# A change to a kernel

A Trainium2 kernel in raw Bass. Each change is traced through the code before it is run; then its result is given, and at the end why.

## The inputs

The reference program's inputs, by name, type and shape:

~~~text
x: float32 [128, 64, 512]
cond_2048: float32 [128, 512]
L0_cond_coupling: float32 [512, 512]
L0_cond_bias: float32 [512]
L1_cond_W_emb: float32 [512, 1024]
L1_cond_b_emb: float32 [1024]
L1_cond_g_norm: float32 [512]
L1_cond_W_qkv: float32 [512, 1536]
L1_cond_g_q: float32 [32]
L1_cond_g_k: float32 [32]
L1_cond_W_out: float32 [512, 512]
~~~

## The kernel

This version passes the check below. Parts that the changes do not touch are left out, as marked.

~~~python
from contextlib import ExitStack
import numpy as np
import concourse.bass as bass
from concourse import mybir
F32 = mybir.dt.float32
F32R = mybir.dt.float32r
I32 = mybir.dt.int32
ALU = mybir.AluOpType
ACT = mybir.ActivationFunctionType
AX = mybir.AxisListType
P = 128
DT, EPSILON, ALPHA, BETA, CLAMP = 0.01, 0.08, 0.7, 0.8, 20.0
HEADS, EPS = 16, 1e-6
STAGES = 4
P_SHIFT = ALPHA / BETA
def rk4_weights():
    q1, q2, q3, q4, p, drive = np.eye(6)
    half = 0.5 * DT
    def dp(q, p_stage):
        return EPSILON * (q - BETA * p_stage)
    p2 = p + half * dp(q1, p)
    p3 = p + half * dp(q2, p2)
# ... lines 23 to 29 left out
    ]
    step = [half, half, DT, DT / 6.0]
    return step, [[float(v) for v in b] for b in base], [float(v) for v in p_next]
def fhn_attention_kernel(nc, x, cond, coupling, bias, w_emb, b_emb, g_norm, w_qkv, g_q, g_k, w_out, out):
    B, T, N = x.shape
    C = N // P
    D = N // HEADS
    HG = P // D
    G = HEADS // HG
    HP = HEADS // 2
    PAIRS = B * T // P
    assert B == P and 2 * T == P and C * P == N and G == C
    A_STEP, BASE, P_NEXT = rk4_weights()
    Q1, Q2, Q3, Q4, PP, DR = range(6)
    NEWTON_STEPS = 3
    ROOT_OPS = 4 + 3 * NEWTON_STEPS
    COMBOS = 9
    x1_scratch = nc.dram_tensor("x1_scratch", (B, T, N), F32, kind="Internal").ap()
    qk_scratch = nc.dram_tensor("qk_scratch", (B, T, 2 * N), F32, kind="Internal").ap()
    v_scratch = nc.dram_tensor("v_scratch", (B, 2, T, N), F32, kind="Internal").ap()
    with ExitStack() as ctx:
        def sb(name, shape, dt=F32):
            return ctx.enter_context(nc.sbuf_tensor(name, shape, dt))
        def sem(name):
            return ctx.enter_context(nc.semaphore(name))
        psum = ctx.enter_context(nc.psum_tensor("psum", [P, 8, 512], F32))
# ... lines 56 to 76 left out
        wout_lo = sb("wout_lo", [P, C, N], F32R)
        q = [sb(f"q{s + 1}", [P, N]) for s in range(STAGES)]
        p_state = sb("p_state", [P, N])
        p_sum = sb("p_sum", [P, N])
        qraw = sb("qraw", [P, N])
        b_term = sb("b_term", [P, N])
        tanh_hi = sb("tanh_hi", [P, N], F32R)
# ... lines 84 to 86 left out
        drive_s = [sb(f"drive_s{n}", [P, N]) for n in range(3)]
        q1_s = [sb(f"q1_s{s}", [P, N]) for s in range(STAGES)]
        base_all = sb("base_all", [P, STAGES * N])
        base = [base_all[:, s * N:(s + 1) * N] for s in range(STAGES)]
        p_s3 = sb("p_s3", [P, N])
        p_s = [base[0], base[1], base[2], p_s3[:, :], p_sum[:, :]]
        x1 = sb("x1", [P, N])
        sq_dump = condT[:, :, :].rearrange("p c n -> p (c n)")
# ... lines 95 to 117 left out
        PT = base_all[:, 0:2 * N].rearrange("p (h n) -> p h n", h=HP)
# ... lines 119 to 122 left out
        QT = sb("QT", [P, G, P])
# ... lines 124 to 135 left out
        bias_ready, gqk_ready, gqk_step = sem("bias_ready"), sem("gqk_ready"), sem("gqk_step")
        q_ready, qT_ready, tanh_hi_ready, tanh_ready, tanh_lo_ready, coupled = (
            sem(n) for n in ("q_ready", "qT_ready", "tanh_hi_ready", "tanh_ready", "tanh_lo_ready", "coupled"))
        sq_ready, cube_ready, b_ready, combos = sem("sq_ready"), sem("cube_ready"), sem("b_ready"), sem("combos")
        drive_ready, drive_s_ready, p_s_ready, q1_s_ready = (
            sem(n) for n in ("drive_ready", "drive_s_ready", "p_s_ready", "q1_s_ready"))
        pd_ready, base_ready, p_sum_ready, qk_copied = sem("pd_ready"), sem("base_ready"), sem("p_sum_ready"), sem("qk_copied")
        x_loaded = [sem(f"x_loaded{k}") for k in range(2)]
        x1_ready, x1_stored, sumsq_ready, rms_ready, xg_ready, xn_ready, xnT_ready = (
# ... lines 145 to 161 left out
        def rows(t):
            return bass.ds(t, 1)
        block = ctx.enter_context(nc.Block())
        @block.sync
        def _(sp):
# ... lines 167 to 181 left out
            def load_x(t, k):
                sp.wait_ge(x1_ready, t - 1)
                sp.dma_start(x_in[k][:, :], x[:, rows(t), :].rearrange("b o n -> b (o n)")).then_inc(x_loaded[k], 16)
            def store_x1(t):
                sp.wait_ge(x1_ready, t + 1)
                sp.dma_start(x1_scratch[:, rows(t), :].rearrange("b o n -> b (o n)"), x1[:, :]).then_inc(x1_stored, 16)
            def store_qk(t):
                sp.wait_ge(qk_copied, t + 1)
                sp.dma_start(qk_scratch[:, rows(t), :].rearrange("b o n -> b (o n)"), qk_row[:, :]).then_inc(qk_stored, 16)
            def store_v(t):
                sp.wait_ge(v_ready, t + 1)
                sp.dma_start(v_scratch[:, :, rows(t), :].rearrange("b e o n -> b e (o n)"), v_row[:, :, :]).then_inc(v_stored, 16)
            def step(t, k, ahead=True):
                if ahead:
                    load_x(t + 1, 1 - k)
                store_x1(t - 1)
                store_qk(t - 2)
                store_v(t - 2)
            load_x(2, 0)
            store_x1(0)
            with sp.Fori(1, T // 2 - 1) as m:
                for k in range(2):
                    step(m * 2 + k, k)
            step(T - 2, 0)
            step(T - 1, 1, ahead=False)
            store_x1(T - 1)
            for t in (T - 2, T - 1):
# ... lines 209 to 217 left out
            def tile_of(a, i):
                return a[bass.ds(i, 1)]
            def load_qk(i, k):
                sp.dma_start(qk_in[k], tile_of(qk_tok, i).rearrange("o p n -> (o p) n")).then_inc(qk_loaded[k], 16)
            def load_vx(i, k):
                sp.dma_start(v_in[k], tile_of(v_tok, i).rearrange("o p b n -> (o p) b n")).then_inc(v_loaded[k], 16)
                sp.dma_start(x1_in[k][:, :], tile_of(x1_tok, i).rearrange("o p n -> (o p) n")).then_inc(x1_loaded[k], 16)
            def store_y(i, k):
                sp.wait_ge(y_ready, i + 1)
                sp.dma_start(tile_of(y_tok, i).rearrange("o p n -> (o p) n"), y_row[k]).then_inc(y_stored[k], 16)
            def refill_qk(i, k):
                sp.wait_ge(qkn_ready, i - 1)
                load_qk(i, k)
# ... lines 231 to 235 left out
            def steady(i, k, qk=True, store=True):
                if qk:
                    refill_qk(i + 4, k)
                if store:
                    sp.wait_ge(O_ready, i)
                    sp.wait_ge(resid_ready, i)
                load_vx(i + 1, 1 - k)
                if store:
                    store_y(i - 1, 1 - k)
# ... lines 245 to 249 left out
            for i in range(PAIRS - 4, PAIRS - 1):
                steady(i, i % 2, qk=False)
            store_y(PAIRS - 2, 0)
            store_y(PAIRS - 1, 1)
            for k in range(2):
                sp.wait_ge(y_stored[k], 16 * (PAIRS // 2))
        @block.tensor
        def _(pe):
            def couple(n):
                for c in range(C):
                    if c == 0:
                        pe.wait_ge(tanh_hi_ready, n + 1)
                    pe.matmul(ps_couple, tanh_hi[:, c * P:(c + 1) * P], couple_hi[:, c, :], start=(c == 0), stop=False)
                for c in range(C):
                    pe.matmul(ps_couple, tanh_hi[:, c * P:(c + 1) * P], couple_lo[:, c, :], start=False, stop=False)
                for c in range(C):
                    if c == 0:
                        pe.wait_ge(tanh_lo_ready, n + 1)
                    mm = pe.matmul(ps_couple, tanh_lo[:, c * P:(c + 1) * P], couple_hi[:, c, :], start=False, stop=(c == C - 1))
                mm.then_inc(coupled, 1)
            def transpose_q(n, src):
                pe.wait_ge(q_ready, n + 1)
                for c in range(C):
                    mm = pe.transpose(ps_qT[:, c * P:(c + 1) * P], src[:, c * P:(c + 1) * P], ident[:, :])
                mm.then_inc(qT_ready, 1)
            PRODUCTS = [(a, w, c) for a, w in ((xnT_hi, wqkv_hi), (xnT_hi, wqkv_lo), (xnT_lo, wqkv_hi)) for c in range(C)]
            def project(t, lo, hi):
                for j in range(lo, hi):
                    part, r = divmod(j, len(PRODUCTS))
                    a, w, c = PRODUCTS[r]
                    if j == 0:
                        pe.wait_ge(xnT_lo_ready, t + 1)
                        if not (isinstance(t, int) and t == 0):
                            pe.wait_ge(qk_copied, t)
                    if r == 0 and part == 2 and not (isinstance(t, int) and t == 0):
                        pe.wait_ge(v_ready, t)
                    mm = pe.matmul(ps_qkv[part], a[:, c, :], w[:, c, part * N:(part + 1) * N],
                                   start=(r == 0), stop=(r == len(PRODUCTS) - 1))
                    if r == len(PRODUCTS) - 1:
                        mm.then_inc(qkv_done, 1)
            def transpose_xn(t):
                pe.wait_ge(xn_ready, t + 1)
                for c in range(C):
                    mm = pe.transpose(ps_xnT[:, c * P:(c + 1) * P], xn[:, c * P:(c + 1) * P], ident[:, :])
                mm.then_inc(xnT_ready, 1)
            pe.wait_ge(ident_ready, 1)
            pe.wait_ge(couple_in, 16)
            for c in range(C):
                for g in range(C):
                    mm = pe.transpose(psum[:, c, g * P:(g + 1) * P], coupling_nat[:, g, c * P:(c + 1) * P], ident[:, :])
                mm.then_inc(coupT_ready, 1)
            pe.wait_ge(cond_in, 16)
            for c in range(C):
                mm = pe.transpose(psum[:, 4, c * P:(c + 1) * P], q[1][:, c * P:(c + 1) * P], ident[:, :])
            mm.then_inc(condT_done, 1)
            pe.wait_ge(wemb_in, 16)
            pe.wait_ge(condT_copied, 1)
            for half in range(2):
                for c in range(C):
                    mm = pe.matmul(psum[:, 5 + half, :], condT[:, c, :], wemb_nat[:, c, half * N:(half + 1) * N],
                                   start=(c == 0), stop=(c == C - 1))
                mm.then_inc(emb_done, 1)
            pe.wait_ge(coup_split, C)
            transpose_q(0, q[0])
            def step(t, stages_ahead, fill_two, fill_one):
                n = t * STAGES
                for s in range(STAGES):
                    couple(n + s)
                    old = fill_two and s < 2
                    new = fill_one and s >= 2
                    lo = 18 + 9 * s if old else 9 * (s - 2)
                    tt = t - 2 if old else t - 1
                    if old or new:
                        project(tt, lo, lo + 4)
                    if s < STAGES - 1 or stages_ahead:
                        transpose_q(n + s + 1, q[(s + 1) % STAGES])
                    if old or new:
                        project(tt, lo + 4, lo + 9)
                    if s == 1 and fill_one:
                        transpose_xn(t - 1)
            pe.wait_ge(emb_read, 2)
            step(0, True, False, False)
            pe.wait_ge(wqkv_split, 1)
            step(1, True, False, True)
            with pe.Fori(1, T // 2 - 1) as m:
                for k in range(2):
                    step(m * 2 + k, True, True, True)
            step(T - 2, True, True, True)
            step(T - 1, False, True, True)
            project(T - 2, 18, 36)
            transpose_xn(T - 1)
            project(T - 1, 0, 36)
            def transpose_qk(i):
                pe.wait_ge(qkn_ready, i + 1)
                for g in range(G):
                    pe.transpose(ps_QT[:, g * P:(g + 1) * P], qk_norm[:, g * P:(g + 1) * P], ident[:, :])
                for g in range(G):
                    mm = pe.transpose(ps_KT[:, g * P:(g + 1) * P], qk_norm[:, N + g * P:N + (g + 1) * P], ident[:, :])
                mm.then_inc(QKT_ready, 1)
            def scores(i):
                pe.wait_ge(QT_copied, i + 1)
                pe.wait_ge(KT_copied, i + 1)
                for g in range(G):
                    for b in range(2):
                        mm = pe.matmul(ps_S[b * T:(b + 1) * T, g * HG * T:(g + 1) * HG * T],
                                       QT[:, g, b * T:(b + 1) * T],
                                       KT_diag[:, g, b, :, :].rearrange("p h k -> p (h k)"), start=True, stop=True)
                    if g % (G // 2) == G // 2 - 1:
                        mm.then_inc(S_ready, 1)
            def transpose_probs(i):
                pe.wait_ge(probs_ready, 2 * i + 2)
                for hp in range(HP):
                    mm = pe.transpose(ps_PT[:, hp * P:(hp + 1) * P],
                                      probs[:, 2 * hp:2 * hp + 2, :].rearrange("p h k -> p (h k)"), ident[:, :])
                mm.then_inc(PT_ready, 1)
            def attend(i, k, m, first):
                if not first:
                    pe.wait_ge(oT_lo_ready, i)
                pe.wait_ge(PT_copied, i + 1)
                pe.wait_ge(v_loaded[k], 16 * m + 16)
                for hp in range(HP):
                    for b in range(2):
                        mm = pe.matmul(ps_O[b * T:(b + 1) * T, hp * 2 * D:(hp + 1) * 2 * D],
                                       PT[:, hp, b * T:(b + 1) * T], v_in[k][:, b, hp * 2 * D:(hp + 1) * 2 * D],
                                       start=True, stop=True)
                mm.then_inc(O_ready, 1)
            def transpose_o(i):
                pe.wait_ge(o_ready, i + 1)
                for c in range(C):
                    mm = pe.transpose(ps_O[:, c * P:(c + 1) * P], o_row[:, c * P:(c + 1) * P], ident[:, :])
                mm.then_inc(oT_ready, 1)
            def project_out(i, fresh=False):
                if not fresh:
                    pe.wait_ge(y_ready, i)
                for j, (a, w) in enumerate(((oT_hi, wout_hi), (oT_hi, wout_lo), (oT_lo, wout_hi))):
                    if j == 0:
                        pe.wait_ge(oT_hi_ready, i + 1)
                    if j == 2:
                        pe.wait_ge(oT_lo_ready, i + 1)
                    for c in range(C):
                        mm = pe.matmul(ps_Y, a[:, c, :], w[:, c, :], start=(j == 0 and c == 0), stop=(j == 2 and c == C - 1))
                mm.then_inc(Y_ready, 1)
            def pair(i, k, m, first=False, fresh=False, score=True, qk=True):
                if score:
                    scores(i + 1)
                attend(i, k, m, first)
                if qk:
                    transpose_qk(i + 2)
                if not first:
                    project_out(i - 1, fresh)
                transpose_o(i)
                if score:
                    transpose_probs(i + 1)
# ... lines 403 to 413 left out
                    pair(m * 2 + k, k, m)
            pair(PAIRS - 2, 0, PAIRS // 2 - 1, qk=False)
            pair(PAIRS - 1, 1, PAIRS // 2 - 1, score=False, qk=False)
            project_out(PAIRS - 1)
        @block.scalar
        def _(act):
            def square_q(n, src):
                act.wait_ge(q_ready, n + 1)
                act.activation(ps_cube, src, ACT.Square).then_inc(sq_ready, 1)
            def tanh(n):
                act.wait_ge(qT_ready, n + 1)
                act.activation(tanh_hi[:, :], ps_qT, ACT.Tanh).then_inc(tanh_hi_ready, 1)
                act.activation(ps_tanh, ps_qT, ACT.Tanh).then_inc(tanh_ready, 1)
            def scale_drive(t, first=False):
                act.wait_ge(drive_ready, t + 1)
                if not first:
                    act.wait_ge(pd_ready, 4 * t)
                for n, f in enumerate((BASE[0][DR], BASE[2][DR], BASE[3][DR])):
                    o = act.activation(drive_s[n][:, :], drive[:, :], ACT.Copy, scale=f)
                o.then_inc(drive_s_ready, 1)
            def scale_p(t, first=False):
                act.wait_ge(combos, COMBOS * t - 2 if not first else 1)
                if not first:
                    act.wait_ge(pd_ready, 4 * t)
                for dst, w in zip(p_s, [BASE[s][PP] for s in range(STAGES)] + [P_NEXT[PP]]):
                    act.activation(dst, p_state[:, :], ACT.Copy, scale=w).then_inc(p_s_ready, 1)
            def scale_q1(t, first=False):
                if not first:
                    act.wait_ge(base_ready, 4 * t)
                for dst, w in zip(q1_s, (BASE[1][Q1], BASE[2][Q1], P_NEXT[Q1], BASE[3][Q1])):
                    act.activation(dst[:, :], q[0][:, :], ACT.Copy, scale=w).then_inc(q1_s_ready, 1)
            def square_x1(t):
                act.wait_ge(x1_ready, t + 1)
                act.activation(sq_dump, x1[:, :], ACT.Square, accum_out=sumsq[:, :]).then_inc(sumsq_ready, 1)
            def copy_qk(t, first=False):
                act.wait_ge(qkv_done, 3 * t + 2)
                if not first:
                    act.wait_ge(qk_stored, 16 * t)
                act.activation(qk_row[:, :], psum[:, 5:7, :].rearrange("p a n -> p (a n)"), ACT.Copy).then_inc(qk_copied, 1)
            def split_xnT(t):
                act.wait_ge(xnT_ready, t + 1)
                act.activation(xnT_hi[:, :, :].rearrange("p c n -> p (c n)"), ps_xnT, ACT.Copy).then_inc(xnT_hi_ready, 1)
            def copy_v(t, first=False):
                act.wait_ge(qkv_done, 3 * t + 3)
                if not first:
                    act.wait_ge(v_stored, 16 * t)
                else:
                    act.wait_ge(zeros_ready, 1)
                v = ps_qkv[2].rearrange("p (h e d) -> p h e d", e=2, d=D)
                for e in range(2):
                    o = act.activation(v_row[:, e, :].rearrange("p (h e d) -> p h e d", e=2, d=D)[:, :, e, :],
                                       v[:, :, e, :], ACT.Copy)
                o.then_inc(v_ready, 1)
            for c in range(C):
                act.wait_ge(coupT_ready, c + 1)
                act.activation(couple_hi[:, c, :], psum[:, c, :], ACT.Copy).then_inc(coup_hi_ready, 1)
            act.wait_ge(condT_done, 1)
            act.activation(condT[:, :, :].rearrange("p c n -> p (c n)"), psum[:, 4, :], ACT.Copy).then_inc(condT_copied, 1)
            act.wait_ge(coup_split, C)
            scale_p(0, first=True)
            scale_drive(0, first=True)
            def step(t, last, fill_two, fill_one, two_first=False, first=False):
                n = t * STAGES
                square_q(n, q[0][:, :])
                tanh(n)
                if fill_one:
                    square_x1(t - 1)
                scale_q1(t, first)
                square_q(n + 1, q[1][:, :])
                tanh(n + 1)
                if fill_two:
                    copy_qk(t - 2, two_first)
                square_q(n + 2, q[2][:, :])
                tanh(n + 2)
                if fill_one:
                    split_xnT(t - 1)
                if not last:
                    scale_drive(t + 1)
                if fill_two:
                    copy_v(t - 2, two_first)
                square_q(n + 3, q[3][:, :])
                tanh(n + 3)
                if not last:
                    scale_p(t + 1)
            step(0, False, False, False, first=True)
            act.wait_ge(wqkv_in, 16)
            for c in range(C):
                for part in range(3):
                    o = act.activation(wqkv_hi[:, c, part * N:(part + 1) * N], wqkv_nat[:, c, part * N:(part + 1) * N], ACT.Copy)
                o.then_inc(wqkv_hi_ready, 1)
            step(1, False, False, True)
            act.wait_ge(wout_in, 16)
            for c in range(C):
                o = act.activation(wout_hi[:, c, :], wout_f32[:, c, :], ACT.Copy)
            o.then_inc(wout_hi_ready, 1)
            step(2, False, True, True, two_first=True)
            step(3, False, True, True)
            with act.Fori(2, T // 2 - 1) as m:
                for k in range(2):
                    step(m * 2 + k, False, True, True)
            step(T - 2, False, True, True)
            step(T - 1, True, True, True)
            square_x1(T - 1)
            copy_qk(T - 2)
# ... lines 518 to 521 left out
            def copy_KT(i):
                act.wait_ge(QKT_ready, i + 1)
                for h in range(HG):
                    r = slice(h * D, (h + 1) * D)
                    o = act.activation(KT_diag[r, :, :, h, :], ps_KT[r, :].rearrange("p (g b k) -> p g b k", g=G, b=2), ACT.Copy)
                o.then_inc(KT_copied, 1)
            def scale_QT(i):
                act.activation(QT[:, :, :].rearrange("p g n -> p (g n)"), ps_QT, ACT.Copy, scale=gqk_col[:, 0:1]).then_inc(QT_copied, 1)
            def square_qk(i, k, m, first=False):
                act.wait_ge(qk_loaded[k], 16 * m + 16)
                if not first:
                    act.wait_ge(qk_sum_ready, i)
                act.activation(qk_sq, qk_in[k], ACT.Square).then_inc(qk_sq_ready, 1)
            def exp(i, first=False):
                if not first:
                    act.wait_ge(PT_ready, i)
                    act.wait_ge(sum_ready, i)
                for half in range(2):
                    h = slice(half * HP, (half + 1) * HP)
                    act.wait_ge(shifted_ready, 2 * i + half + 1)
                    act.activation(probs[:, h, :], shifted[:, h, :], ACT.Exp).then_inc(probs_ready, 1)
            def copy_PT(i):
                act.wait_ge(PT_ready, i + 1)
                act.activation(base_all[:, 0:2 * N], ps_PT, ACT.Copy).then_inc(PT_copied, 1)
            def split_oT(i):
                act.wait_ge(oT_ready, i + 1)
                act.activation(oT_hi[:, :, :].rearrange("p c n -> p (c n)"), ps_O, ACT.Copy).then_inc(oT_hi_ready, 1)
            def pair(i, k, m, score=True, qk=True, square=True):
                if score:
                    exp(i + 1)
                if qk:
                    copy_KT(i + 2)
                    scale_QT(i + 2)
                if square:
                    square_qk(i + 4, k, m + 2)
                split_oT(i)
                if score:
                    copy_PT(i + 1)
# ... lines 560 to 581 left out
        def _(dve):
            stt = dve.scalar_tensor_tensor
            def cube(n, src):
                dve.wait_ge(sq_ready, n + 1)
                stt(ps_cube, ps_cube, -3.0, src, ALU.add, ALU.mult).then_inc(cube_ready, 1)
            def tanh_split(n):
                dve.wait_ge(tanh_ready, n + 1)
                dve.tensor_tensor(tanh_lo[:, :], ps_tanh, tanh_hi[:, :].bitcast(F32), ALU.subtract).then_inc(tanh_lo_ready, 1)
            def b_of(n, s):
                dve.wait_ge(cube_ready, n + 1)
                stt(b_term[:, :], ps_cube, -A_STEP[s] / 3.0, base[s][:, :], ALU.mult, ALU.add).then_inc(b_ready, 1)
            def combine(dst, src, w, add):
                return stt(dst[:, :], src[:, :], w, add[:, :], ALU.mult, ALU.add)
            def next_q(n, s, dst, done):
                dve.wait_ge(b_ready, n + 1)
                dve.wait_ge(coupled, n + 1)
                stt(dst[:, :], ps_couple, A_STEP[s], b_term[:, :], ALU.mult, ALU.add).then_inc(done, 1)
            def norm_x(t):
                dve.wait_ge(rms_ready, t + 1)
                stt(xg[:, :], x1[:, :], rms[:, 0:1], gs_row[:, :], ALU.mult, ALU.mult).then_inc(xg_ready, 1)
            def split_xnT(t):
                dve.wait_ge(xnT_hi_ready, t + 1)
                flat = "p c n -> p (c n)"
                dve.tensor_tensor(xnT_lo[:, :, :].rearrange(flat), ps_xnT, xnT_hi[:, :, :].bitcast(F32).rearrange(flat),
                                  ALU.subtract).then_inc(xnT_lo_ready, 1)
            dve.wait_ge(cond_in, 16)
            dve.tensor_copy(q[0][:, :], q[1][:, :]).then_inc(q_ready, 1)
            dve.tensor_scalar(p_state[:, :], q[1][:, :], -P_SHIFT, None, ALU.add).then_inc(combos, 1)
            dve.wait_ge(rows_in, 48)
            dve.tensor_scalar(bias_row[:, :], bias_row[:, :], -P_SHIFT, None, ALU.add).then_inc(bias_ready, 1)
            for c in range(C):
                dve.wait_ge(coup_hi_ready, c + 1)
                dve.tensor_tensor(couple_lo[:, c, :], psum[:, c, :], couple_hi[:, c, :].bitcast(F32), ALU.subtract).then_inc(coup_split, 1)
            dve.wait_ge(emb_done, 2)
            dve.tensor_tensor(shift_row[:, :], psum[:, 6, :], emb_bias[:, N:2 * N], ALU.add).then_inc(emb_read, 1)
            dve.tensor_tensor(emb_bias[:, 0:N], psum[:, 5, :], emb_bias[:, 0:N], ALU.add).then_inc(emb_read, 1)
            dve.wait_ge(emb_read, 2)
            stt(gs_row[:, :], emb_bias[:, 0:N], 1.0, gs_row[:, :], ALU.add, ALU.mult).then_inc(emb_step, 1)
            dve.wait_ge(emb_step, 1)
            dve.tensor_scalar(gs_row[:, :], gs_row[:, :], float(np.sqrt(N)), None, ALU.mult).then_inc(emb_step, 1)
            dve.wait_ge(gcols_in, 16 * 2 * HG)
            dve.tensor_tensor(gqk_col[:, :], gq_col[:, :], gk_col[:, :], ALU.mult).then_inc(gqk_step, 1)
            dve.wait_ge(gqk_step, 1)
            dve.tensor_scalar(gqk_col[:, :], gqk_col[:, :], float(D) * float(D) ** -0.5, None, ALU.mult).then_inc(gqk_ready, 1)
            dve.wait_ge(emb_step, 2)
            def step(t, fill_one):
                n = t * STAGES
                c0 = COMBOS * t + 1
                cube(n, q[0][:, :])
                tanh_split(n)
                dve.wait_ge(base_ready, 4 * t + 1)
                b_of(n, 0)
                next_q(n, 0, q[1], q_ready)
                if fill_one:
                    norm_x(t - 1)
                cube(n + 1, q[1][:, :])
                tanh_split(n + 1)
                dve.wait_ge(base_ready, 4 * t + 2)
                b_of(n + 1, 1)
                dve.wait_ge(base_ready, 4 * t + 3)
                combine(base[2], q[1], BASE[2][Q2], base[2]).then_inc(combos, 1)
                next_q(n + 1, 1, q[2], q_ready)
                dve.wait_ge(p_sum_ready, t + 1)
                combine(p_sum, q[1], P_NEXT[Q2], p_sum).then_inc(combos, 1)
                cube(n + 2, q[2][:, :])
                dve.wait_ge(combos, c0 + 2)
                combine(p_sum, q[2], P_NEXT[Q3], p_sum).then_inc(combos, 1)
                tanh_split(n + 2)
                dve.wait_ge(combos, c0 + 1)
                b_of(n + 2, 2)
                if fill_one:
                    split_xnT(t - 1)
                dve.wait_ge(base_ready, 4 * t + 4)
                combine(base[3], q[1], BASE[3][Q2], base[3]).then_inc(combos, 1)
                next_q(n + 2, 2, q[3], q_ready)
                dve.wait_ge(q_ready, n + 4)
                dve.wait_ge(combos, c0 + 3)
                combine(p_sum, q[3], P_NEXT[Q4], p_sum).then_inc(combos, 1)
                dve.wait_ge(combos, c0 + 5)
                dve.wait_ge(p_s_ready, 5 * t + 5)
                dve.tensor_scalar(p_state[:, :], p_sum[:, :], CLAMP - P_SHIFT, -CLAMP - P_SHIFT, ALU.min, ALU.max).then_inc(combos, 1)
                cube(n + 3, q[3][:, :])
                dve.wait_ge(combos, c0 + 4)
                combine(base[3], q[2], BASE[3][Q3], base[3]).then_inc(combos, 1)
                tanh_split(n + 3)
                dve.wait_ge(combos, c0 + 7)
                combine(base[3], q[3], BASE[3][Q4], base[3]).then_inc(combos, 1)
                dve.wait_ge(combos, c0 + 8)
                b_of(n + 3, 3)
                next_q(n + 3, 3, qraw, combos)
                dve.wait_ge(combos, c0 + 9)
                if fill_one:
                    dve.wait_ge(x1_ready, t)
                dve.tensor_scalar(q[0][:, :], qraw[:, :], CLAMP, -CLAMP, ALU.min, ALU.max).then_inc(q_ready, 1)
            step(0, False)
            for c in range(C):
                dve.wait_ge(wqkv_hi_ready, c + 1)
                o = dve.tensor_tensor(wqkv_lo[:, c, :], wqkv_nat[:, c, :], wqkv_hi[:, c, :].bitcast(F32), ALU.subtract)
            o.then_inc(wqkv_split, 1)
            step(1, True)
            dve.wait_ge(wout_hi_ready, 1)
            dve.tensor_tensor(wout_lo[:, :, :], wout_f32[:, :, :], wout_hi[:, :, :].bitcast(F32), ALU.subtract).then_inc(wout_split, 1)
            with dve.Fori(1, T // 2) as m:
                for k in range(2):
                    step(m * 2 + k, True)
            norm_x(T - 1)
            split_xnT(T - 1)
            def sum_qk(i):
                dve.wait_ge(qk_sq_ready, i + 1)
                dve.tensor_reduce(head_sum[:, :], qk_sq.rearrange("p (h d) -> p h d", d=D), AX.X, ALU.add).then_inc(qk_sum_ready, 1)
            def head_root(i, lo=0, hi=ROOT_OPS):
                r0 = ROOT_OPS * i
                for j in range(lo, hi):
                    if j == 0:
                        dve.wait_ge(qk_sum_ready, i + 1)
                        o = dve.tensor_scalar(head_eps[:, :], head_sum[:, :], D * EPS, None, ALU.add)
                    elif j == 1:
                        o = dve.tensor_scalar(head_half[:, :], head_sum[:, :], D * EPS, -0.5, ALU.add, ALU.mult)
                    elif j == 2:
                        dve.wait_ge(qk_root, r0 + 1)
                        o = dve.tensor_scalar(head_tmp[:, :].bitcast(I32), head_eps[:, :].bitcast(I32), 1, None,
                                              ALU.logical_shift_right)
                    elif j == 3:
                        dve.wait_ge(qk_root, r0 + 3)
                        if not (isinstance(i, int) and i == 0):
                            dve.wait_ge(qkn_ready, i)
                        o = dve.tensor_scalar(head_rms[:, :].bitcast(I32), head_tmp[:, :].bitcast(I32), -1.0,
                                              float(0x5F3759DF), ALU.mult, ALU.add)
                    else:
                        dve.wait_ge(qk_root, r0 + j)
                        if j % 3 == 1:
                            o = dve.tensor_tensor(head_tmp[:, :], head_rms[:, :], head_rms[:, :], ALU.mult)
                        elif j % 3 == 2:
                            o = dve.tensor_tensor(head_tmp[:, :], head_tmp[:, :], head_half[:, :], ALU.mult)
                        else:
                            o = stt(head_rms[:, :], head_tmp[:, :], 1.5, head_rms[:, :], ALU.add, ALU.mult)
                    o.then_inc(qk_root, 1)
            def shift(i):
                S = ps_S.rearrange("p (h k) -> p h k", k=T)
                halves = [slice(half * HP, (half + 1) * HP) for half in range(2)]
                for n, h in enumerate(halves):
                    dve.wait_ge(S_ready, 2 * i + n + 1)
                    dve.tensor_reduce(neg_max[:, h], S[:, h, :], AX.X, ALU.max, negate=True).then_inc(max_ready, 1)
                for n, h in enumerate(halves):
                    dve.wait_ge(max_ready, 2 * i + n + 1)
                    dve.tensor_tensor(shifted[:, h, :], S[:, h, :], neg_max[:, h].unsqueeze(2).to_broadcast([P, HP, T]),
                                      ALU.add).then_inc(shifted_ready, 1)
            def sum_probs(i):
                dve.wait_ge(probs_ready, 2 * i + 2)
                dve.tensor_reduce(row_sum[:, :], probs[:, :, :], AX.X, ALU.add).then_inc(sum_ready, 1)
            def invert_sum(i):
                dve.wait_ge(sum_ready, i + 1)
                dve.reciprocal(row_rcp[:, :], row_sum[:, :]).then_inc(rcp_ready, 1)
            def norm_o(i, first=False):
                dve.wait_ge(rcp_ready, i + 1)
                dve.wait_ge(O_ready, i + 1)
                if not first:
                    dve.wait_ge(resid_ready, i)
                dve.tensor_tensor(o_row[:, :].rearrange("p (h d) -> p h d", d=D), ps_O.rearrange("p (h d) -> p h d", d=D),
                                  row_rcp[:, :].unsqueeze(2).to_broadcast([P, HEADS, D]), ALU.mult).then_inc(o_ready, 1)
            def split_oT(i):
                dve.wait_ge(oT_hi_ready, i + 1)
                flat = "p c n -> p (c n)"
                dve.tensor_tensor(oT_lo[:, :, :].rearrange(flat), ps_O, oT_hi[:, :, :].bitcast(F32).rearrange(flat),
                                  ALU.subtract).then_inc(oT_lo_ready, 1)
            def finish(i, k, m, fresh=False):
                dve.wait_ge(Y_ready, i + 1)
                dve.wait_ge(resid_ready, i + 1)
                if not fresh:
                    dve.wait_ge(y_stored[k], 16 * m)
                dve.tensor_tensor(y_row[k], ps_Y, resid[:, :], ALU.add).then_inc(y_ready, 1)
            def pair(i, k, m, score=True, root=True, fresh=False, first=False):
                if score:
# ... lines 755 to 765 left out
                if root:
                    head_root(i + 3, 4, 9)
                if not first:
                    finish(i - 1, 1 - k, m - 1 + k, fresh)
                if root:
# ... lines 771 to 787 left out
            pair(PAIRS - 3, 1, PAIRS // 2 - 2, root=False)
            pair(PAIRS - 2, 0, PAIRS // 2 - 1, root=False)
            pair(PAIRS - 1, 1, PAIRS // 2 - 1, score=False, root=False)
            finish(PAIRS - 1, 1, PAIRS // 2 - 1)
        @block.gpsimd
        def _(pool):
            def add(dst, a, b):
                return pool.tensor_tensor(dst[:, :], a[:, :], b[:, :], ALU.add)
            def add_p(t, s, first=False):
                if s == 0:
                    pool.wait_ge(drive_s_ready, t + 1)
                if s == 3 and not first:
                    pool.wait_ge(b_ready, 4 * t)
                pool.wait_ge(p_s_ready, 5 * t + s + 1)
                pool.tensor_tensor(base[s], drive_s[(0, 0, 1, 2)[s]][:, :], p_s[s], ALU.add).then_inc(pd_ready, 1)
            def add_q1(t, s):
                if s == 0:
                    pool.wait_ge(q_ready, 4 * t + 1)
                    src = q[0]
                else:
                    pool.wait_ge(q1_s_ready, 4 * t + (0, 1, 2, 4)[s])
                    src = q1_s[(0, 0, 1, 3)[s]]
                pool.wait_ge(pd_ready, 4 * t + s + 1)
                add(base[s], base[s], src).then_inc(base_ready, 1)
            def start_p_sum(t):
                pool.wait_ge(p_s_ready, 5 * t + 5)
                pool.wait_ge(q1_s_ready, 4 * t + 3)
                add(p_sum, p_sum, q1_s[2]).then_inc(p_sum_ready, 1)
            def make_drive(t, k, m, first=False):
                pool.wait_ge(x_loaded[k], 16 * m + 16)
                if not first:
                    pool.wait_ge(drive_s_ready, t)
                add(drive, x_in[k], bias_row).then_inc(drive_ready, 1)
            def make_x1(t, k, first=False):
                pool.wait_ge(q_ready, 4 * t + 5)
                if not first:
                    pool.wait_ge(x1_stored, 16 * t)
                add(x1, x_in[k], q[0]).then_inc(x1_ready, 1)
            def rms_x(t, first=False):
                pool.wait_ge(sumsq_ready, t + 1)
                if first:
                    pool.wait_ge(half_ready, 2)
                pool.tensor_tensor(sumsq_eps[:, :], sumsq[:, :], eps_col[:, :], ALU.add).then_inc(sumsq_eps_ready, 1)
                pool.wait_ge(sumsq_eps_ready, t + 1)
                pool.tensor_tensor(rms[:, :], sumsq_eps[:, :], minus_half[:, :], ALU.pow).then_inc(rms_ready, 1)
            def shift_x(t, first=False):
                pool.wait_ge(xg_ready, t + 1)
                if not first:
                    pool.wait_ge(xnT_ready, t)
                add(xn, xg, shift_row).then_inc(xn_ready, 1)
            pool.memset(ident[:, :], 0.0).then_inc(ident_zero, 1)
            pool.wait_ge(ident_zero, 1)
            pool.affine_select(out=ident[:, :], in_=ident[:, :], compare_op=ALU.not_equal, fill=1.0,
                               base=0, pattern=[[-1, P]], channel_multiplier=1).then_inc(ident_ready, 1)
            pool.memset(minus_half[:, :], -0.5).then_inc(half_ready, 1)
            pool.memset(eps_col[:, :], N * EPS).then_inc(half_ready, 1)
            pool.wait_ge(bias_ready, 1)
            make_drive(0, 0, 0, first=True)
            add_p(0, 0)
            add_p(0, 1)
            pool.memset(v_row[:, :, :], 0.0).then_inc(zeros_ready, 1)
            def step(t, k, m, last, fill_one, x_first=False):
                add_q1(t, 0)
                if fill_one:
                    make_x1(t - 1, 1 - k, x_first)
                add_q1(t, 1)
                if fill_one:
                    rms_x(t - 1, x_first)
                add_p(t, 2)
                add_q1(t, 2)
                if fill_one:
                    if x_first:
                        pool.wait_ge(emb_read, 2)
                    shift_x(t - 1, x_first)
                start_p_sum(t)
                if not last:
                    make_drive(t + 1, 1 - k, m + k)
                add_p(t, 3, first=not fill_one)
                add_q1(t, 3)
                if not last:
                    add_p(t + 1, 0)
                    add_p(t + 1, 1)
            step(0, 0, 0, False, False)
            step(1, 1, 0, False, True, x_first=True)
            pool.wait_ge(wqkv_split, 1)
            pool.memset(KT_diag[:, :, :, :, :], 0.0).then_inc(zeros_ready, 1)
            with pool.Fori(1, T // 2 - 1) as m:
                for k in range(2):
                    step(m * 2 + k, k, m, False, True)
            step(T - 2, 0, T // 2 - 1, False, True)
            step(T - 1, 1, T // 2 - 1, True, True)
            make_x1(T - 1, 1)
            rms_x(T - 1)
            shift_x(T - 1)
            def residual(i, k, m, first=False):
                pool.wait_ge(o_ready, i + 1)
                pool.wait_ge(x1_loaded[k], 16 * m + 16)
                if not first:
                    pool.wait_ge(y_ready, i)
                add(resid, o_row, x1_in[k]).then_inc(resid_ready, 1)
            def norm_qk(i, k, first=False):
                pool.wait_ge(qk_root, ROOT_OPS * (i + 1))
                if not first:
                    pool.wait_ge(QKT_ready, i)
                pool.tensor_tensor(qk_norm[:, :].rearrange("p (h d) -> p h d", d=D), qk_in[k].rearrange("p (h d) -> p h d", d=D),
                                   head_rms[:, :].unsqueeze(2).to_broadcast([P, 2 * HEADS, D]), ALU.mult).then_inc(qkn_ready, 1)
# ... lines 894 to 905 left out
_INS = ["x", "cond_2048", "L0_cond_coupling", "L0_cond_bias", "L1_cond_W_emb", "L1_cond_b_emb", "L1_cond_g_norm",
        "L1_cond_W_qkv", "L1_cond_g_q", "L1_cond_g_k", "L1_cond_W_out"]
def kernel(**inputs):
# ... lines 909 to 914 left out
    for name in _INS:
        a = _np.ascontiguousarray(inputs[name])
        arrays[f"in_{name}"] = a
        args.append(nc.dram_tensor(f"in_{name}", a.shape, _mybir.dt.from_np(a.dtype), kind="ExternalInput").ap())
    shape = inputs["x"].shape
    args.append(nc.dram_tensor("out_0", shape, _mybir.dt.float32, kind="ExternalOutput").ap())
# ... lines 921 to 924 left out
~~~

## The check

Each version is built for the chip and then run in the instruction-level simulator with its race detector on. The run must end, and the outputs must be finite and agree with the reference within bounds. A version can fail by a data race, a semaphore race, a deadlock, NaN or inf, wrong values, a read of memory that it has not written, or a refusal by the build. The simulator fills memory that was never written with NaN and refuses most reads of bytes that still belong to an earlier tile.

## Change 1, to the kernel above

~~~diff
--- before.py
+++ after.py
@@ -267,8 +267,8 @@
                         pe.wait_ge(tanh_lo_ready, n + 1)
                     mm = pe.matmul(ps_couple, tanh_lo[:, c * P:(c + 1) * P], couple_hi[:, c, :], start=False, stop=(c == C - 1))
                 mm.then_inc(coupled, 1)
-            def transpose_q(n, src):
-                pe.wait_ge(q_ready, n + 1)
+            def transpose_q(src, ready, count):
+                pe.wait_ge(ready, count)
                 for c in range(C):
                     mm = pe.transpose(ps_qT[:, c * P:(c + 1) * P], src[:, c * P:(c + 1) * P], ident[:, :])
                 mm.then_inc(qT_ready, 1)
@@ -310,21 +310,25 @@
                                    start=(c == 0), stop=(c == C - 1))
                 mm.then_inc(emb_done, 1)
             pe.wait_ge(coup_split, C)
-            transpose_q(0, q[0])
-            def step(t, stages_ahead, fill_two, fill_one):
+            transpose_q(q[0], q_ready, 1)
+            BEFORE, AFTER = (5, 5, 5, 5), (5, 2, 5, 4)
+            FIRST = (BEFORE[2] + AFTER[2] + BEFORE[3] + AFTER[3], 36 - BEFORE[1] - AFTER[1], 0, BEFORE[2] + AFTER[2])
+            assert FIRST[0] + BEFORE[0] + AFTER[0] == FIRST[1]
+            def step(t, ahead, fill_two, fill_one):
                 n = t * STAGES
                 for s in range(STAGES):
                     couple(n + s)
-                    old = fill_two and s < 2
-                    new = fill_one and s >= 2
-                    lo = 18 + 9 * s if old else 9 * (s - 2)
-                    tt = t - 2 if old else t - 1
-                    if old or new:
-                        project(tt, lo, lo + 4)
-                    if s < STAGES - 1 or stages_ahead:
-                        transpose_q(n + s + 1, q[(s + 1) % STAGES])
-                    if old or new:
-                        project(tt, lo + 4, lo + 9)
+                    lo, mid, hi = FIRST[s], FIRST[s] + BEFORE[s], FIRST[s] + BEFORE[s] + AFTER[s]
+                    fill = fill_two if s < 2 else fill_one
+                    of = t - 2 if s < 2 else t - 1
+                    if fill:
+                        project(of, lo, mid)
+                    if s < STAGES - 1:
+                        transpose_q(q[s + 1], q_ready, n + s + 2)
+                    elif ahead:
+                        transpose_q(qraw, combos, COMBOS * (t + 1) + 1)
+                    if fill:
+                        project(of, mid, hi)
                     if s == 1 and fill_one:
                         transpose_xn(t - 1)
             pe.wait_ge(emb_read, 2)
@@ -336,7 +340,7 @@
                     step(m * 2 + k, True, True, True)
             step(T - 2, True, True, True)
             step(T - 1, False, True, True)
-            project(T - 2, 18, 36)
+            project(T - 2, FIRST[0], 36)
             transpose_xn(T - 1)
             project(T - 1, 0, 36)
             def transpose_qk(i):
@@ -431,17 +435,20 @@
                 for n, f in enumerate((BASE[0][DR], BASE[2][DR], BASE[3][DR])):
                     o = act.activation(drive_s[n][:, :], drive[:, :], ACT.Copy, scale=f)
                 o.then_inc(drive_s_ready, 1)
-            def scale_p(t, first=False):
-                act.wait_ge(combos, COMBOS * t - 2 if not first else 1)
-                if not first:
-                    act.wait_ge(pd_ready, 4 * t)
-                for dst, w in zip(p_s, [BASE[s][PP] for s in range(STAGES)] + [P_NEXT[PP]]):
-                    act.activation(dst, p_state[:, :], ACT.Copy, scale=w).then_inc(p_s_ready, 1)
-            def scale_q1(t, first=False):
-                if not first:
+            def scale_p(t, lo, hi, first=False):
+                if lo == 0:
+                    act.wait_ge(combos, COMBOS * t - 2 if not first else 1)
+                for s in range(lo, hi):
+                    if s == 3 and not first:
+                        act.wait_ge(pd_ready, 4 * t)
+                    w = P_NEXT[PP] if s == STAGES else BASE[s][PP]
+                    act.activation(p_s[s], p_state[:, :], ACT.Copy, scale=w).then_inc(p_s_ready, 1)
+            def scale_q1(t, lo, hi, first=False):
+                if lo == 0 and not first:
                     act.wait_ge(base_ready, 4 * t)
-                for dst, w in zip(q1_s, (BASE[1][Q1], BASE[2][Q1], P_NEXT[Q1], BASE[3][Q1])):
-                    act.activation(dst[:, :], q[0][:, :], ACT.Copy, scale=w).then_inc(q1_s_ready, 1)
+                for s in range(lo, hi):
+                    w = (BASE[1][Q1], P_NEXT[Q1], BASE[2][Q1], BASE[3][Q1])[s]
+                    act.activation(q1_s[s][:, :], q[0][:, :], ACT.Copy, scale=w).then_inc(q1_s_ready, 1)
             def square_x1(t):
                 act.wait_ge(x1_ready, t + 1)
                 act.activation(sq_dump, x1[:, :], ACT.Square, accum_out=sumsq[:, :]).then_inc(sumsq_ready, 1)
@@ -470,15 +477,18 @@
             act.wait_ge(condT_done, 1)
             act.activation(condT[:, :, :].rearrange("p c n -> p (c n)"), psum[:, 4, :], ACT.Copy).then_inc(condT_copied, 1)
             act.wait_ge(coup_split, C)
-            scale_p(0, first=True)
+            scale_p(0, 0, 3, first=True)
             scale_drive(0, first=True)
             def step(t, last, fill_two, fill_one, two_first=False, first=False):
                 n = t * STAGES
                 square_q(n, q[0][:, :])
                 tanh(n)
+                scale_q1(t, 0, 1, first)
+                scale_p(t, 3, 5, first)
+                scale_q1(t, 1, 2, first)
                 if fill_one:
                     square_x1(t - 1)
-                scale_q1(t, first)
+                scale_q1(t, 2, 4, first)
                 square_q(n + 1, q[1][:, :])
                 tanh(n + 1)
                 if fill_two:
@@ -487,14 +497,14 @@
                 tanh(n + 2)
                 if fill_one:
                     split_xnT(t - 1)
-                if not last:
-                    scale_drive(t + 1)
                 if fill_two:
                     copy_v(t - 2, two_first)
                 square_q(n + 3, q[3][:, :])
                 tanh(n + 3)
                 if not last:
-                    scale_p(t + 1)
+                    scale_p(t + 1, 0, 1)
+                    scale_drive(t + 1)
+                    scale_p(t + 1, 1, 3)
             step(0, False, False, False, first=True)
             act.wait_ge(wqkv_in, 16)
             for c in range(C):
@@ -632,6 +642,9 @@
                 dve.wait_ge(base_ready, 4 * t + 1)
                 b_of(n, 0)
                 next_q(n, 0, q[1], q_ready)
+                dve.wait_ge(q_ready, n + 2)
+                dve.wait_ge(p_sum_ready, t + 1)
+                combine(p_sum, q[1], P_NEXT[Q2], p_sum).then_inc(combos, 1)
                 if fill_one:
                     norm_x(t - 1)
                 cube(n + 1, q[1][:, :])
@@ -641,13 +654,12 @@
                 dve.wait_ge(base_ready, 4 * t + 3)
                 combine(base[2], q[1], BASE[2][Q2], base[2]).then_inc(combos, 1)
                 next_q(n + 1, 1, q[2], q_ready)
-                dve.wait_ge(p_sum_ready, t + 1)
-                combine(p_sum, q[1], P_NEXT[Q2], p_sum).then_inc(combos, 1)
+                dve.wait_ge(combos, c0 + 1)
+                dve.wait_ge(q_ready, n + 3)
+                combine(p_sum, q[2], P_NEXT[Q3], p_sum).then_inc(combos, 1)
                 cube(n + 2, q[2][:, :])
+                tanh_split(n + 2)
                 dve.wait_ge(combos, c0 + 2)
-                combine(p_sum, q[2], P_NEXT[Q3], p_sum).then_inc(combos, 1)
-                tanh_split(n + 2)
-                dve.wait_ge(combos, c0 + 1)
                 b_of(n + 2, 2)
                 if fill_one:
                     split_xnT(t - 1)
@@ -657,10 +669,10 @@
                 dve.wait_ge(q_ready, n + 4)
                 dve.wait_ge(combos, c0 + 3)
                 combine(p_sum, q[3], P_NEXT[Q4], p_sum).then_inc(combos, 1)
+                cube(n + 3, q[3][:, :])
                 dve.wait_ge(combos, c0 + 5)
                 dve.wait_ge(p_s_ready, 5 * t + 5)
                 dve.tensor_scalar(p_state[:, :], p_sum[:, :], CLAMP - P_SHIFT, -CLAMP - P_SHIFT, ALU.min, ALU.max).then_inc(combos, 1)
-                cube(n + 3, q[3][:, :])
                 dve.wait_ge(combos, c0 + 4)
                 combine(base[3], q[2], BASE[3][Q3], base[3]).then_inc(combos, 1)
                 tanh_split(n + 3)
@@ -805,14 +817,14 @@
                     pool.wait_ge(q_ready, 4 * t + 1)
                     src = q[0]
                 else:
-                    pool.wait_ge(q1_s_ready, 4 * t + (0, 1, 2, 4)[s])
-                    src = q1_s[(0, 0, 1, 3)[s]]
+                    pool.wait_ge(q1_s_ready, 4 * t + (0, 1, 3, 4)[s])
+                    src = q1_s[(0, 0, 2, 3)[s]]
                 pool.wait_ge(pd_ready, 4 * t + s + 1)
                 add(base[s], base[s], src).then_inc(base_ready, 1)
             def start_p_sum(t):
                 pool.wait_ge(p_s_ready, 5 * t + 5)
-                pool.wait_ge(q1_s_ready, 4 * t + 3)
-                add(p_sum, p_sum, q1_s[2]).then_inc(p_sum_ready, 1)
+                pool.wait_ge(q1_s_ready, 4 * t + 2)
+                add(p_sum, p_sum, q1_s[1]).then_inc(p_sum_ready, 1)
             def make_drive(t, k, m, first=False):
                 pool.wait_ge(x_loaded[k], 16 * m + 16)
                 if not first:
@@ -851,6 +863,7 @@
                 if fill_one:
                     make_x1(t - 1, 1 - k, x_first)
                 add_q1(t, 1)
+                start_p_sum(t)
                 if fill_one:
                     rms_x(t - 1, x_first)
                 add_p(t, 2)
@@ -859,12 +872,10 @@
                     if x_first:
                         pool.wait_ge(emb_read, 2)
                     shift_x(t - 1, x_first)
-                start_p_sum(t)
-                if not last:
-                    make_drive(t + 1, 1 - k, m + k)
                 add_p(t, 3, first=not fill_one)
                 add_q1(t, 3)
                 if not last:
+                    make_drive(t + 1, 1 - k, m + k)
                     add_p(t + 1, 0)
                     add_p(t + 1, 1)
             step(0, 0, 0, False, False)
~~~

### Trace

**1. Inventory, in diff order.**
- PE `transpose_q(src, ready, count)`: the semaphore and count become parameters; it touches `ps_qT` and `qT_ready`.
- PE `step`: `BEFORE`/`AFTER`/`FIRST` re-split the 36 projection matmuls. The next step's first transpose reads `qraw` on `combos`, no longer `q[0]` on `q_ready`.
- PE tail: `project(T - 2, FIRST[0], 36)`.
- ACT `scale_p` and `scale_q1` take ranges. The `pd_ready` wait stays only for s = 3, and `q1_s` slots 1 and 2 swap meaning.
- ACT `step`: `scale_p(t, 3, 5)` moves into step t, and `scale_drive(t + 1)` moves to the end.
- DVE `step`: two `p_sum` combines move earlier; `cube(n + 3)` goes before the `p_state` write.
- Pool: new `q1_s` indices and counts, `start_p_sum` earlier, `make_drive` later.

**2. Projection split.**
The asserts and `psum` shape fit C = 4, N = 512, so `PRODUCTS` has 12 entries and the parts are j = 0–11, 12–23, 24–35. FIRST = (5+5+5+4, 36−5−2, 0, 10) = (19, 29, 0, 10). The ranges are s=2: 0–10, s=3: 10–19, s=0: 19–29, s=1: 29–36 (ends exclusive). The assert reads 19+10 = 29.
- t = 1 (`fill_two` false): project(0) does 0–19. t = 2 does 19–36 of tile 0, then 0–19 of tile 1.
- t = T−1: tile T−3 finishes and tile T−2 gets 0–19; the tail does 19–36. Nothing is skipped or repeated.

**3. Do the projection waits still resolve?**
In step t, `project(t-2)` meets j = 24 after the s=0 transpose and waits `v_ready` ≥ t−2, supplied by `copy_v(t-3)` in ACT step t−1. `copy_qk(t-2)` needs `qkv_done` 3(t−2)+2: j = 23 lies in 19–24, before that transpose. j = 0 of `project(t-1)` waits `qk_copied` ≥ t−1 from `copy_qk(t-2)`, which ACT runs before `tanh(n+2)`; PE reaches j = 0 after `couple(n+2)`. `copy_v(t-2)` needs j = 35, at s=1. `transpose_xn(t-1)` still follows j = 35, so `xnT_hi` is rewritten only after its readers; the Trainium skill's TensorE page states that matmuls complete in program order. No cycle appears.

**4. Count the `combos` increments.**
With c0 = 9t+1, the new DVE order is: p_sum+q1 (c0+1), base[2]+q1 (+2), p_sum+q2 (+3), base[3]+q1 (+4), p_sum+q3 (+5), p_state (+6), base[3]+q2 (+7), base[3]+q3 (+8), qraw (+9).
The waits: p_sum+q2 on +1; `b_of(n+2,2)` on +2; p_sum+q3 on +3; p_state on +5; base[3]+q2 on +4; base[3]+q3 on +7; the last `b_of` on +8; the clamp on +9. Each names its producer. All increments come from the one DVE queue, strict FIFO on the PSUM page of the Trainium skill. ACT waits 9(t+1)−2 = c0+6, the `p_state` write.

**5. Is `qraw` ready when PE reads it, and safe afterwards?**
PE waits `COMBOS * (t + 1) + 1` = 9t+10 = c0+9, the increment of `next_q(n + 3, 3, qraw, combos)`. For t = 0 that is 10, and it cannot be reached earlier. The next write of `qraw`, in step t+1, waits `coupled` n+8, which PE issues after this transpose.
`ps_qT` itself: both tanh reads of stage n+3 precede `tanh_ready` n+4, then `tanh_lo_ready`, `coupled`, `next_q`, `combos`. So the overwrite is ordered.
The transposed value is now unclamped. Its only consumer is tanh, and the clamp is at ±20, where tanh is ±1 to float32. Square, cube, x1 and `scale_q1` still read clamped `q[0]` behind `q_ready`. No visible value change follows.

**6. ACT `scale_p` without the `pd_ready` wait.**
Could `act.activation(p_s[s], ...)` for s = 0–2 overwrite a base still in use? For t+1 it waits c0+6. By then DVE has passed `b_of` 0, 1 and 2, each confirmed by the `b_ready` wait in `next_q`, and `base_ready` 4t+4, which covers the pool adds. Hence it is ordered.
s = 3 writes `p_s3`, read by `add_p(t-1,3)`; `pd_ready` 4t counts that add (after pool step 0 the count is 6, its fourth being `add_p(0,3)`). s = 4 writes `p_sum`, whose last reader was the `p_state` write of t−1, at 9t−2, awaited by ACT in the preceding `scale_p(t, 0, 1)`.
The delayed `p_state` reads finish before DVE rewrites it: `dve.wait_ge(p_s_ready, 5 * t + 5)`. `p_s_ready` order remains s = 0..4; at the start 3 come before the loop and 2 in step 0.

**7. `q1_s` slots.**
Weights in order: BASE[1], P_NEXT, BASE[2], BASE[3]. Pool s=1 uses slot 0 at 4t+1; `start_p_sum` slot 1 at 4t+2; s=2 slot 2 at 4t+3; s=3 slot 3 at 4t+4. All match. Rewriting slot 1 next step: ACT has already seen c0+6, behind DVE's `p_sum_ready` t+1 wait.

**8. DVE moves.**
The p_sum+q1 combine waits `q_ready` n+2 (its q[1]) and `p_sum_ready` t+1. p_sum+q2 waits `q_ready` n+3. `cube(n+3)` needs `sq_ready` n+4 from ACT, which needs `q_ready` n+4, incremented before it; nothing on ACT before that square now needs c0+6.

**9. Cycle search.**
DVE's early `p_sum_ready` needs pool `add_q1(t,0)`, `make_x1(t-1)`, `add_q1(t,1)` and ACT's `scale_p(t,3,5)` and `scale_q1(t,1,2)`. ACT reaches these after `tanh(n)`, before `square_x1`. `make_x1(t-1)` waits `q_ready` 4t+1 and `x1_stored` 16(t−1), a store issued in SP step t−1, whose predecessors need only copies and `x1_ready` counts already made.
Pool then runs `rms_x`, `add_q1(t,2)`, and `shift_x`, which needs `norm_x` just after the combine; `square_x1` on ACT precedes `scale_q1(t,2,4)` and needs only `make_x1`. All advance.
At the step's end, `scale_drive(t+1)` waits `drive_ready` t+2; pool makes it after `add_q1(t,3)`, with x loaded once `x1_ready` = t. `add_p(t+1,0)` then waits `drive_s_ready` t+2 and `p_s_ready` 5t+6, both supplied by ACT without needing `add_p(t+1,*)`. `pd_ready` 4t+4 protects `drive_s`; `drive_s_ready` t+1 protects `drive`.
For t = T−1, `last` suppresses both sides, and PE's `ahead` is False.

**10. Unseen lines.**
The attention buffers' aliases and SP's waits before the second phase are left out. The printed semaphore totals per step are unchanged, and no judgement is made on the rest.

**11. Weighing.**
Nothing printed fails. The riskiest new access is PE's read of `qraw` before the clamp; `transpose_q(qraw, combos, COMBOS * (t + 1) + 1)` closes its ordering, and tanh saturation its value. The forecast is a pass, with residual doubt over hidden aliases.

Verdict before the run: it passes the check (chance of passing: 90 in 100).

### Result

The version passed the check.

## Why change 1 passed

A near version failed with a data race:

~~~text
RaceCondition: Single-core race (core 0)
READ(q2) without proper synchronization with prior op WRITE(q2) which is DVE instruction #17, but this READ is only synchronized with DVE instructions through #16.
Prior Instruction I-2213 : DVE TensorScalarPtr wait:S[coupled]>=1 out=[dt.float32@q2_set:[[512, 128], [1, 512]]] in=[dt.float32@psum_set:[[4096, 128], [1, 512]], 0.005, dt.float32@b_term_set:[[512, 128], [1, 512]]] op0=AluOpType.mult reverse0=False op1=AluOpType.add reverse1=False apply_transpose=False is_tensor_scalar_addr=False is_scalar_tensor_tensor=True is_tensor_tensor_scan=False negate_second_output=False  update:S[q_ready]++1
[cut]
~~~

From that version to this one:

~~~diff
--- before.py
+++ after.py
@@ -643,4 +643,5 @@
                 b_of(n, 0)
                 next_q(n, 0, q[1], q_ready)
+                dve.wait_ge(q_ready, n + 2)
                 dve.wait_ge(p_sum_ready, t + 1)
                 combine(p_sum, q[1], P_NEXT[Q2], p_sum).then_inc(combos, 1)
~~~

The easiest place to break was the `p_sum` combine, moved to stand directly behind `next_q(n, 0, q[1], q_ready)` on the Vector queue. It reads the `q[1]` that this instruction has just written.

`dve.wait_ge(q_ready, n + 2)` keeps it right. `q_ready` is 1 after the opening copy and n + 2 after stage 0's update, so the wait names the write itself.

The near version lacked only that line. Its message has prior I-2213, an output on `q2` with factor 0.005 and `wait:S[coupled]>=1`: stage 0 at n = 0. Counting the printed Vector instructions, #16 is `b_of(0, 0)` and #17 is `next_q(0, 0, ...)`. The reader is not named; it is likely the combine that follows. The remaining `p_sum_ready` wait comes from Pool, which waits on `p_s_ready` and `q1_s_ready`; neither follows #17.

The message decides the case: on the Vector queue a queued read needs a wait or an explicit drain ordering it after the write. The VectorE page agrees, since its DRAIN does not make a same-engine read-after-write safe. A chip run of either version: not run.

In the kernel before, the combine stood after `cube(n + 1, ...)`. That waits for `sq_ready` n + 2, which ACT raises only after its own `q_ready` wait.

The trace in hindsight. The forecast was right. Step 8 decided it: "The p_sum+q1 combine waits `q_ready` n+2 (its q[1])", though without saying that FIFO issue alone would not have ordered the read. Step 11 ranked the `qraw` read as riskiest; the near run shows the stage 0 combine was the tested edge.

Step 10 is false: "The printed semaphore totals per step are unchanged". `p_s_ready` in step T−1 goes from 0 to 2 and the opening from 5 to 3; the sum stays 5T. The other recounts agree: ranges 19, 29, 0, 10, the `combos` order and count 10 at t = 0.

The result settles the doubt on hidden aliases for the simulator only. Step 10 leaves the unprinted lines unjudged.

When a Vector instruction is moved up directly behind the one that writes its operand, check that a wait that covers that write (on its own increment, or on one raised only after such a wait) or an explicit drain precedes it, because the wait that covered it before may have belonged to an instruction it has now passed.
